# A change to a kernel

A Trainium2 kernel in raw Bass. Each change is traced through the code before it is run; then its result is given, and at the end why.

## The inputs

The reference program's inputs, by name, type and shape:

~~~text
x: float32 [64, 32, 256]
ctx_1024: float32 [64, 257, 256]
mask_Bx1xSxS2_bf0: bool [64, 1, 32, 257]
L0_xattn_q_w: float32 [256, 256]
L0_xattn_q_b: float32 [256]
L0_xattn_k_w: float32 [256, 256]
L0_xattn_k_b: float32 [256]
L0_xattn_v_w: float32 [256, 256]
L0_xattn_v_b: float32 [256]
L0_xattn_o_w: float32 [256, 256]
L0_xattn_o_b: float32 [256]
L0_attn_Wq: float32 [256, 256]
L0_attn_bq: float32 [256]
L0_attn_Wk: float32 [256, 256]
L0_attn_bk: float32 [256]
L0_attn_Wv: float32 [256, 256]
L0_attn_bv: float32 [256]
L0_attn_Wo: float32 [256, 256]
L0_attn_bo: float32 [256]
L0_ffn_weight: float8_e4m3fn [256, 256]
L0_ffn_weight_scale: float32 []
L0_ffn_bias: float32 [256]
L1_xattn_w_q: float32 [256, 256]
L1_xattn_b_q: float32 [256]
L1_xattn_w_k: float32 [256, 256]
L1_xattn_b_k: float32 [256]
L1_xattn_w_v: float32 [256, 256]
L1_xattn_b_v: float32 [256]
L1_xattn_w_o: float32 [256, 256]
L1_xattn_b_o: float32 [256]
L1_attn_gate_w1: float32 [256, 64]
L1_attn_gate_b1: float32 [64]
L1_attn_gate_w2: float32 [64, 32]
L1_attn_gate_b2: float32 [32]
L1_attn_U_w: float32 [256, 32]
L1_attn_V_w: float32 [256, 32]
L1_attn_conv_w: float32 [256, 3]
L1_attn_out_w: float32 [32, 256]
L1_attn_out_b: float32 [256]
L1_ffn_router_w: float32 [256, 8]
L1_ffn_router_b: float32 [8]
L1_ffn_sw1: float32 [256, 512]
L1_ffn_sb1: float32 [512]
L1_ffn_sw2: float32 [512, 256]
L1_ffn_sb2: float32 [256]
L1_ffn_rw1: float32 [8, 256, 512]
L1_ffn_rb1: float32 [8, 512]
L1_ffn_rw2: float32 [8, 512, 256]
L1_ffn_rb2: float32 [8, 256]
~~~

## The kernel

This version passes the check below. Parts that the changes do not touch are left out, as marked.

~~~python
from contextlib import ExitStack
import numpy as np
import concourse.bass as bass
from concourse import mybir
F32 = mybir.dt.float32
F32R = mybir.dt.float32r
BF16 = mybir.dt.bfloat16
I32 = mybir.dt.int32
U8 = mybir.dt.uint8
FP8 = mybir.dt.float8e4
ALU = mybir.AluOpType
ACT = mybir.ActivationFunctionType
AX = mybir.AxisListType
B, S, D = 64, 32, 256
SK = 257
SP = SK + SK % 2
P = 128
NT = B * S // P
BT = P // S
H, DH = 16, 16
G = H // BT
DO = DH + 1
L = BT
LAST = 32
KC = D // P
U = 4
R, GH = 32, 64
E, HID = 8, 512
HM = HID // P
TG = 4
TOP = 2
SLOTS = (TOP * B * S + E * (P - 1)) // P
# ... lines 33 to 36 left out
def build(nc, a):
    with ExitStack() as ctx:
        def sb(name, shape, dt=F32):
# ... lines 40 to 43 left out
        def x1_sb(name, shape, dt=F32):
# ... lines 45 to 48 left out
        psum = ctx.enter_context(nc.psum_tensor("psum", [P, 8, 512], F32))
        x = sb("x", [P, NT, D])
        ln_rstd = sb("ln_rstd", [P, NT])
        ident = sb("ident", [P, P])
# ... lines 53 to 64 left out
        def hold(eng, semaphore, count):
            if eng not in passed:
                passed[eng] = sem(f"passed_{len(passed)}")
            eng.wait_ge(semaphore, count)
            eng.sem_inc(passed[eng], 1)
# ... lines 70 to 82 left out
        def pool_rstd(pool, stats, count, g):
# ... lines 84 to 88 left out
            own = slice(g * U, (g + 1) * U)
# ... lines 90 to 143 left out
        def small_tensor(pe):
# ... lines 145 to 149 left out
            def step(n, live):
# ... lines 151 to 181 left out
                if live(0):
                    t, u = n(0)
                    c = layer(t)
                    kv = sm_cT if c.cross else sm_xT
# ... lines 186 to 199 left out
                    nc.tensor.matmul(psum[:, QK + t % 2, :], bias_pick[:], c.b_parts[:], start=False, stop=True,
                                     skip_group_check=True).then_inc(sm["qk_done"], 1)
                if live(0):
                    t, u = n(0)
                    c = layer(t)
                    kv = sm_cT if c.cross else sm_xT
# ... lines 206 to 281 left out
        def small_vector(dve):
            def bias(c):
# ... lines 284 to 288 left out
            def step(n, live):
# ... lines 290 to 360 left out
                if live(2):
                    t, u = n(2)
                    dve.wait_ge(sm["exp_ready"], t + 1)
                    if t >= U:
                        dve.wait_ge(sm["pv_done"], t - U + 1)
                    nc.vector.transpose(sm_pT[:, u, :], sm_p[:, u, :]).then_inc(sm["pT_ready"], 1)
# ... lines 367 to 374 left out
        def pool_bias(pool, norm_ready, x_biased, bias_ready, b_o):
            pool.wait_ge(bias_ready, 1)
            with pool.Fori(0, NT) as t:
                pool.wait_ge(norm_ready, t + 1)
                nc.gpsimd.tensor_tensor(x[:, t, :], x[:, t, :], b_o, ALU.add).then_inc(x_biased, 1)
        def small_bias(eng, c):
            def split(ins):
                ins.then_inc(sm["bias_split"], 1)
                split.count += 1
                eng.wait_ge(sm["bias_split"], split.count)
            split.count = 6 * smalls.index(c)
            low = slice(2 * S, P)
            eng.wait_ge(c.qk_bias_loaded, 16)
# ... lines 388 to 393 left out
        def small_pool(pool):
            for g in range(NT // U):
                pool_rstd(pool, x_stats, U * (g + 1), g)
                if g == 0:
                    pool.wait_ge(consts_loaded, 16 * 5)
                    nc.gpsimd.tensor_copy(bias_pick[:], bias_rows[:].broadcast_to([P, P])).then_inc(consts_cast, 1)
                    nc.gpsimd.tensor_copy(ident_b[:], ident[:]).then_inc(consts_cast, 1)
                    nc.gpsimd.tensor_copy(causal_b[:], causal[:]).then_inc(consts_cast, 1)
            for t in range(len(smalls) * NT):
# ... lines 403 to 406 left out
                nc.gpsimd.tensor_tensor(x[:, r, :], x[:, r, :], c.b_o[:], ALU.add).then_inc(sm["x_biased"], 1)
# ... lines 408 to 414 left out
                if t == 23:
                    pool.wait_ge(x1["last_high"], 1)
                    nc.gpsimd.tensor_tensor(x1_cls[1][:], x1_cl[:], x1_cls[0][:].bitcast(F32), ALU.subtract).then_inc(x1["last_split"], 1)
# ... lines 418 to 448 left out
        def ffn_magic(dve, i):
            for u in range(U):
                if i > 0:
                    dve.wait_ge(f8["q_ready"], U * (i - 1) + u + 1)
# ... lines 453 to 459 left out
        def ffn_outputs(dve, i):
            dve.wait_ge(f8["total_ready"], i + 1)
            for u in range(U):
                t = U * i + u
                dve.wait_ge(f8["out_done"], U * i + 2 * (u // 2 + 1))
                dve.wait_ge(f8["x_biased"], t + 1)
# ... lines 466 to 469 left out
        def ffn_vector(dve):
# ... lines 471 to 473 left out
            for i in range(ROUNDS):
# ... lines 475 to 479 left out
                for u in range(U):
                    dve.wait_ge(f8["added"], U * i + u + 1)
                    nc.vector.tensor_tensor(f8_q[:, u, :], f8_xn[:, i % 2, u, :], f8_magic[:, u, :], ALU.subtract).then_inc(f8["q_ready"], 1)
            x1_context(dve, 0, 0)
            ffn_outputs(dve, ROUNDS - 1)
        def ffn_pool(pool):
            pool.wait_ge(f8["w_ready"], 1)
            pool_rstd(pool, sm["stats_ready"], NT + 3 * U, 2)
            for i in range(ROUNDS):
# ... lines 489 to 494 left out
                for u in range(U):
                    t = U * i + u
                    pool.wait_ge(f8["norm_ready"], t + 1)
                    nc.gpsimd.tensor_tensor(x[:, t, :], x[:, t, :], f8_bias[:], ALU.add).then_inc(f8["x_biased"], 1)
# ... lines 499 to 502 left out
        def ffn_tensor(pe, i):
            pe.wait_ge(f8["w_ready"], 1)
            for v in range(PAIRS):
                pe.wait_ge(f8["q_ready"], U * i + 2 * v + 2)
# ... lines 507 to 513 left out
            for v in range(PAIRS):
# ... lines 515 to 517 left out
                for u in range(2 * v, 2 * v + 2):
                    for k in range(KC):
                        mm = nc.tensor.matmul(fed(u), f8_qT[:, u, k, :], f8_w[:, k, :], start=(k == 0), stop=(k == KC - 1),
                                              skip_group_check=True)
# ... lines 522 to 528 left out
        def ffn_scalar(act):
            def scale(i):
                act.wait_ge(f8["inv_ready"], i + 1)
                for u in range(U):
                    v = f8_xn[:, i % 2, u, :]
                    nc.scalar.activation(v, v, ACT.Identity, scale=f8_inv[:, u:u + 1]).then_inc(f8["scaled"], 1)
# ... lines 535 to 537 left out
            for i in range(ROUNDS):
                if i + 1 < ROUNDS:
                    scale(i + 1)
                for v in range(PAIRS):
# ... lines 542 to 544 left out
                    nc.scalar.activation(f8_qT[:, 2 * v:2 * v + 2, :, :].rearrange("p u k s -> p (u k s)"),
                                         psum[:, v, :].bitcast(BF16)[:, 0:2 * D], ACT.Copy).then_inc(f8["qT_ready"], 2)
# ... lines 547 to 564 left out
        x1_bk = x1_sb("x1_bk", [P, KC])
        x1_bv = x1_sb("x1_bv", [P, KC, P])
        x1_bo = x1_sb("x1_bo", [P, D])
        x1_ctx = x1_sb("x1_ctx", [P, KC, BT * SP])
        x1_cl = x1_sb("x1_cl", [P, KC, NT * LAST])
        x1_cls = [x1_sb(f"x1_cl{n}", [P, KC, NT * LAST], F32R) for n in ("h", "l")]
        x1_vl = x1_sb("x1_vl", [P, NT // U, D])
        x1_mask8 = x1_sb("x1_mask8", [P, BT * SK], U8)
        x1_wks = [x1_sb(f"x1_wk{n}", [P, KC, D], F32R) for n in ("h", "l")]
        x1_wvs = [x1_sb(f"x1_wv{n}", [P, KC, D], F32R) for n in ("h", "l")]
        row_pick = x1_sb("row_pick", [P, D])
        half_scale = x1_sb("half_scale", [P, 2])
# ... lines 577 to 584 stand in the diff
            pe.wait_ge(x1["weights_loaded"], 16 * 9)
            pe.wait_ge(sm["o_ready"], len(smalls) * NT)
            for k in range(KC):
                mm = nc.tensor.matmul(psum[:, 6, 0:D], x1_bv[:, k, :], x1_wo[:, k, :], start=(k == 0), stop=(k == KC - 1))
# ... lines 589 to 591 left out
        def x1_last_values(pe):
            pe.wait_ge(x1["last_split"], 1)
            pe.wait_ge(x1["w_split"], 4)
            for g in range(NT // U):
# ... lines 596 to 598 left out
                mm.then_inc(x1["vl_done"], 1)
        def x1_last_scalar(act):
            for v in range(PAIRS):
                act.wait_ge(x1["vl_done"], 2 * (v + 1))
                nc.scalar.activation(x1_vl[:, 2 * v:2 * v + 2, :].rearrange("p g c -> p (g c)"), psum[:, 4 + v, :],
                                     ACT.Copy).then_inc(x1["vl_ready"], 2)
        def queries_tensor(pe, i):
            if i == 0:
                pe.wait_ge(x1["vl_ready"], NT // U)
# ... lines 608 to 619 left out
            for m in range(KC):
                if i > 0:
                    pe.wait_ge(x1["q_ready"], KC * (i - 1) + m + 1)
# ... lines 623 to 634 left out
        def queries_scalar(act, i):
            if i > 0:
                act.wait_ge(x1["q_done"], KC * i)
            for v in range(PAIRS):
                act.wait_ge(x1["xT_done"], PAIRS * i + v + 1)
                nc.scalar.activation(x1_xT[:, :, v * 2 * P:(v + 1) * 2 * P].rearrange("p k (u s) -> p k u s", u=2),
                                     psum[:, 4 + v, :].rearrange("p (u k s) -> p k u s", u=2, k=KC), ACT.Copy).then_inc(x1["xT_ready"], 1)
            for m in range(KC):
                act.wait_ge(x1["q_done"], KC * i + m + 1)
                nc.scalar.activation(x1_qT[:, m, i * U * P:(i + 1) * U * P], psum[:, 6 + m, :], ACT.Identity,
                                     bias=x1_bq[:, m:m + 1]).then_inc(x1["q_ready"], 1)
        def context_high(act, t, par, k):
            act.wait_ge(x1["ctx_loaded"], 16 * (t + 1))
            nc.scalar.activation(x1_cs[par][0][:, k, :], x1_ctx[:, k, :], ACT.Copy).then_inc(x1["ctx_high"], 1)
# ... lines 649 to 674 stand in the diff
                    tile(t, t % 2, t > 0, t < NT, t < NT - 1)
                return
            tile(0, 0, False, True, True)
            with eng.Fori(0, (NT - 2) // 2) as i:
# ... lines 679 to 682 left out
        def exact(out, pairs, first, last, **kw):
            for n, (v, w) in enumerate(pairs):
                mm = nc.tensor.matmul(out, v, w, start=(first and n == 0), stop=(last and n == len(pairs) - 1), **kw)
            return mm
        def parts(v, w):
# ... lines 688 to 736 stand in the diff
                    pe.wait_ge(x1["max_ready"], J * t + G * b)
                for m in range(KC):
                    for rg in range(G):
                        rows = slice(32 * rg, 32 * rg + 32)
# ... lines 741 to 775 stand in the diff
                    mm = nc.tensor.matmul(psum[S * j:S * (j + 1), 7, 0:D], x1_plT[rows, j * S:(j + 1) * S], x1_vlbd[rows, (t - 1) // U, j, :],
                                          start=False, stop=True, skip_group_check=True)
# ... lines 778 to 805 stand in the diff
                    mix_turn(pe, 0)
                tile(t, *rest)
# ... lines 808 to 848 stand in the diff
                        if b == 0:
                            dve.wait_ge(x1["mask_ready"], 1 + t + 1)
                        hold(dve, x1["scores_done"], BT * t + b + 1)
                        for rg in range(G):
                            n = column(b, rg)
                            if before or b > 0:
                                hold(dve, x1["exp_ready"], J * t + G * (b - 1) + rg + 1)
                            nc.vector.tensor_tensor_reduce(out=x1_s[:, rg, :], in0=psum[:, 2 + rg, 0:SK], in1=x1_mask[par][:, b, :], scale=1.0,
                                                           scalar=-2 * MASKED, op0=ALU.add, op1=ALU.min,
                                                           accum_out=x1_nmax[:, par, n:n + 1]).then_inc(x1["max_ready"], 1)
                    if b == 0 and before:
                        dve.wait_ge(x1["exp_ready"], J * t)
                        nmax, rinv = x1_nmax[:, 1 - par, :], x1_rinv[:]
                        nc.vector.tensor_scalar(x1_void[:], nmax, 1e10, 0.0, ALU.mult, ALU.mult)
# ... lines 863 to 896 stand in the diff
            dve.wait_ge(x1["stats_ready"], NT)
        def x1_pool_weights(pool):
            pool.wait_ge(x1["weights_loaded"], 16 * 9)
            for w, (high, low) in ((x1_wk, x1_wks), (x1_wv, x1_wvs)):
# ... lines 901 to 903 left out
        def x1_context(eng, t, par):
            high, low = x1_cs[par]
            eng.wait_ge(x1["ctx_high"], KC * (t + 1))
            eng.tensor_tensor(low[:], x1_ctx[:], high[:].bitcast(F32), ALU.subtract).then_inc(x1["ctx_split"], 1)
        def x1_queries(pool, t, par):
            if isinstance(t, int) and t == 0:
                pool.wait_ge(tables_loaded, 16 * 3)
                pool.wait_ge(x1["q_ready"], KC)
            for half in range(2):
                for m in range(KC):
                    ins = nc.gpsimd.tensor_tensor(x1_qs[:, par, m, :, half * S:(half + 1) * S],
                                                  x1_qT[:, m, bass.ds(t * P, P)].rearrange("p (b s) -> p b s", s=S),
                                                  half_scale[:, half:half + 1].unsqueeze(2).broadcast_to([P, BT, S]), ALU.mult)
            ins.then_inc(x1["q_spread"], 1)
        def last_rows(pool):
            pool.wait_ge(x1["vl_ready"], NT // U)
            shape = [P, 2, BT, 2 * DH]
            for g in range(NT // U):
# ... lines 922 to 928 stand in the diff
            pool.wait_ge(x1["bias_ready"], 1)
            pool.wait_ge(x1["norm_ready"], NT)
            pool.wait_ge(x1["q_ready"], KC * NT // U)
            def tile(t, par, before, own, after):
                if after:
                    if before:
                        pool.wait_ge(x1["scores_done"], BT * t + 1)
                    x1_context(pool, t + 1, 1 - par)
                    x1_queries(pool, t + 1, 1 - par)
                if own:
                    row = x[:, bass.ds(t, 1), :].rearrange("p o c -> p (o c)")
                    nc.gpsimd.tensor_tensor(row, row, x1_bo[:], ALU.add).then_inc(x1["x_biased"], 1)
# ... lines 941 to 961 left out
        def mix_vector(dve):
# ... lines 963 to 966 left out
            def convolve(i):
                dve.wait_ge(mx["xT_ready"], U * (i + 1))
                for n, (j, to, source) in enumerate(((0, slice(1, S), slice(0, S - 1)), (2, slice(0, S - 1), slice(1, S)))):
                    for k in range(KC):
                        if n > 0:
                            dve.wait_ge(mx["conv_part"], KC * i + k + 1)
                        rows = lambda v: v[i % 2][:, k, :].rearrange("p (b s) -> p b s", s=S)
# ... lines 974 to 1007 left out
        def mix_tensor(pe):
            pe.wait_ge(mx["weights_loaded"], 16 * 7)
            pe.wait_ge(mx["one_ready"], 2)
            for i in range(ROUNDS):
# ... lines 1012 to 1035 left out
                for v in range(PAIRS):
                    for n in range(2):
                        u = 2 * v + n
                        mm = nc.tensor.matmul(mixed(v)[:, n * D:(n + 1) * D], mx_glob[:, u * P:(u + 1) * P], mx_wo[:], start=False, stop=True,
                                              skip_group_check=True)
                    mm.then_inc(mx["out_done"], 2)
        def mix_normalise(act, i):
            group_ready(act, "mix1", i)
            for u in range(U):
                t = U * i + u
                nc.scalar.activation(sm_xn[:, u, :], x[:, t, :], ACT.Identity, bias=ln_shift[:, t:t + 1],
                                     scale=ln_rstd[:, t:t + 1]).then_inc(mx["norm_ready"], 1)
        def mix_scalar(act):
            nc.scalar.preload_act_table(ACT.Sigmoid)
            act.wait_ge(mx["weights_loaded"], 16 * 7)
            def take(i):
                if i > 1:
                    act.wait_ge(mx["y_ready"], KC * (i - 1))
                for v in range(PAIRS):
                    act.wait_ge(mx["xT_done"], U * i + 2 * v + 2)
                    source = turned(v).rearrange("p (u k s) -> p k u s", u=2, k=KC)
                    own = slice(v * 2 * P, (v + 1) * 2 * P)
                    nc.scalar.activation(mx_xT[i % 2][:, :, own].rearrange("p k (u s) -> p k u s", u=2), source, ACT.Copy)
                    for k in range(KC):
                        ins = nc.scalar.activation(mx_y[i % 2][:, k, own].rearrange("p (u s) -> p u s", u=2), source[:, k], ACT.Copy,
# ... lines 1061 to 1064 left out
            for i in range(ROUNDS):
                act.wait_ge(mx["huv_done"], i + 1)
                nc.scalar.activation(mx_h[:], psum[0:GH, 1, :], ACT.Relu, bias=mx_b1[:, 0:1]).then_inc(mx["h_ready"], 1)
# ... lines 1068 to 1070 left out
                nc.scalar.activation(mx_gate[on_u, :], psum[on_u, 3, :], ACT.Sigmoid, bias=mx_b2[on_u, 0:1]).then_inc(mx["gate_ready"], 1)
# ... lines 1072 to 1077 left out
        def back_pool(pool):
            pool_rstd(pool, x1["stats_ready"], NT, ROUNDS - 1)
            for g in range(NG):
# ... lines 1081 to 1083 left out
                for u in range(U):
                    t = U * g + u
                    ready(pool, "norm_ready", t + 1)
                    nc.gpsimd.tensor_tensor(x[:, t, :], x[:, t, :], me_b2[:], ALU.add).then_inc(me["x_biased"], 1)
# ... lines 1088 to 1100 left out
        def ready(eng, name, n):
            eng.wait_ge(me[name], (NT if name in used or name in later else 2 * NT if name in early else 0) + n)
# ... lines 1103 to 1105 left out
        me_rows = nc.dram_tensor("moe1_rows", (NT * P, D), F32).ap()
# ... lines 1107 to 1142 left out
        def moe_take(act, g, v):
            n = PAIRS * g + v
            ready(act, "xT_done", n + 1)
            nc.scalar.activation(me_xT[:, :, n * 2 * P:(n + 1) * 2 * P].rearrange("p k (u s) -> p k u s", u=2),
                                 turned_tokens().rearrange("p (u k s) -> p k u s", u=2, k=KC),
                                 ACT.Copy).then_inc(me["xT_ready"], 1)
        def moe_exp(act):
            nc.scalar.preload_act_table(ACT.Exp)
            act.wait_ge(me["logits_read"], 1)
            nc.scalar.activation(me_pr[:], me_pr[:], ACT.Exp).then_inc(me["exp_ready"], 1)
        def moe_gates(dve):
# ... lines 1154 to 1157 left out
            nc.vector.tensor_tensor(me_pr[:], me_pr[:], me_st[:].unsqueeze(2).broadcast_to(wide), ALU.subtract).then_inc(me["logits_read"], 1)
            dve.wait_ge(me["exp_ready"], 1)
# ... lines 1160 to 1175 left out
        def moe_slots(dve):
            ready(dve, "counted", 1)
            wide = [P, E, NT]
            before, count = (counts(k).rearrange("p (e t) -> p e t", e=E) for k in range(2))
# ... lines 1180 to 1197 left out
            place = [P, TOP * NT, SLOTS]
            nc.vector.tensor_tensor(me_at, me_high[:].unsqueeze(2).broadcast_to(place),
                                    me_first[:].unsqueeze(1).broadcast_to(place), ALU.is_equal).then_inc(me["high_ready"], 1)
# ... lines 1201 to 1212 left out
        def tokens_here(c):
            here = [P, NT, P]
            n = slice(c * NT, (c + 1) * NT)
            nc.vector.tensor_tensor(me_here[:, n, :], me_low[:, n].unsqueeze(2).broadcast_to(here),
                              me_lane[:].unsqueeze(1).broadcast_to(here), ALU.is_equal).then_inc(me["here_ready"], 1)
        def moe_list(dve):
            ready(dve, "listed", 1)
            row, tile = (psum[:, 7, v * SLOTS:(v + 1) * SLOTS] for v in range(2))
# ... lines 1221 to 1226 left out
            nc.vector.tensor_scalar(me_token[:], me_goal[:], B * S - 1, None, ALU.bitwise_and).then_inc(me["list_ready"], 1)
# ... lines 1228 to 1320 left out
        def down_high(act, part):
# ... lines 1322 to 1324 left out
            for e in W2_ORDER[part * E // 2:(part + 1) * E // 2]:
                nc.scalar.activation(me_w2h[:, e, :], me_w[:, e, 1, :], ACT.Copy).then_inc(me["w2_high"], 1)
# ... lines 1327 to 1334 left out
        def slot_tensor(pe):
# ... lines 1336 to 1339 left out
            def turn(i):
                pe.wait_ge(row_loaded[i % SB], 16 * (i // SB + 1))
                if i >= 2:
                    ready(pe, "sT_ready", i - 1)
                for k in range(KC):
                    mm = nc.tensor.transpose(psum[:, 4 + i % 2, k * P:(k + 1) * P], me_row[:, i % SB, k * P:(k + 1) * P], ident[:])
                mm.then_inc(me["sT_done"], 1)
            turn(0)
            e = expert_of(pe, 0)
            for i in range(SLOTS + 1):
# ... lines 1350 to 1361 left out
                if i > 0:
# ... lines 1363 to 1367 left out
                    for m in range(HM):
                        cols = slice(m * D, (m + 1) * D)
# ... lines 1370 to 1374 left out
                own = e
                if i + 1 < SLOTS:
                    e = expert_of(pe, i + 1)
        def slot_scalar(act):
            def turn(i):
                ready(act, "sT_done", i + 1)
                if i >= 2:
                    ready(act, "s_up_done", i - 1)
                nc.scalar.activation(me_sT[:, i % 2].rearrange("p k s -> p (k s)"), psum[:, 4 + i % 2, 0:D], ACT.Copy).then_inc(me["sT_ready"], 1)
# ... lines 1384 to 1386 left out
            for i in range(SLOTS):
# ... lines 1388 to 1393 left out
                for m in range(HM):
                    ins = nc.scalar.activation(me_hT[:, i % 2, m, :], psum[:, i % 2, m * P:(m + 1) * P], ACT.Gelu,
                                               bias=me_eb1[:, bass.ds(e, 1), m:m + 1].rearrange("p e m -> p (e m)"))
# ... lines 1397 to 1400 left out
                nc.scalar.activation(me_hTh[:, i % 2], me_hT[:, i % 2], ACT.Copy).then_inc(me["s_h_high"], 1)
        def slot_vector(dve):
# ... lines 1403 to 1405 left out
            def up_weights(i):
# ... lines 1407 to 1409 left out
                nc.vector.tensor_copy(me_up[i % 2], me_w[:, bass.ds(e, 1), 0, :].rearrange("p e c -> p (e c)")).then_inc(me["up_w_ready"], 1)
# ... lines 1411 to 1436 left out
        def moe_pool(pool):
            ready(pool, "list_ready", 1)
            pool.wait_ge(me["rows_written"], 16 * NG)
            def gather(i):
                if i >= SB:
                    ready(pool, "sT_done", i - SB + 1)
                nc.gpsimd.indirect_dma_start(me_row[:, i % SB, :], None, me_rows,
                                             bass.IndirectOffsetOnAxis(me_token[:, i:i + 1], 0)).then_inc(row_loaded[i % SB], 16)
# ... lines 1445 to 1452 left out
        def moe_sync(sp):
# ... lines 1454 to 1464 left out
            rows = me_rows.rearrange("(t p) c -> p t c", p=P)
            for gr in range(NG):
                ready(sp, "norm_ready", TG * (gr + 1))
                sp.dma_start(rows[:, TG * gr:TG * (gr + 1), :], me_xn[:, TG * gr:TG * (gr + 1), :]).then_inc(me["rows_written"], 16)
# ... lines 1469 to 1482 left out
        with Scratch() as scratch:
# ... lines 1484 to 1514 left out
            sm_pT = scratch("sm_pT", [P, U, H * S])
            sm_o = scratch("sm_o", [P, U, D])
            sm_oT = scratch("sm_oT", [P, U, KC, P])
        with Scratch() as scratch:
            x1_p = scratch("x1_p", [P, J, SK])
            x1_k = scratch("x1_k", [P, 2, KC, SP])
            x1_s = scratch("x1_s", [P, G, SK])
            x1_xT = scratch("x1_xT", [P, KC, U * P])
            x1_qT = scratch("x1_qT", [P, KC, NT * P])
# ... lines 1524 to 1539 stand in the diff
            mx_gate = scratch("mx_gate", [GH + R, U * P])
            mx_sum = scratch("mx_sum", [GH + R, U * P])
            mx_gu = scratch("mx_gu", [GH + R, U * P])
            mx_glob = scratch("mx_glob", [GH + R, U * P])
        x1_weights.close()
# ... lines 1545 to 1719 left out
        def _(pool):
            pool.sem_inc(x1["mask_ready"], 1)
# ... lines 1722 to 1731 left out
def layout(inputs):
    f = {k: np.asarray(v) for k, v in inputs.items()}
    out = {}
    rows = lambda w: np.ascontiguousarray(w.reshape(KC, P, -1).transpose(1, 0, 2))
# ... lines 1736 to 1748 left out
    for name, q, k, v, o, perm in (
# ... lines 1750 to 1757 left out
        out[f"{name}_w_qkv"] = rows(np.concatenate([w[0][:, perm], w[1][:, perm], w[2]], axis=1))
        out[f"{name}_w_o"] = rows(w[3])
        out[f"{name}_b_qk"] = wide(np.concatenate([b[0][perm], b[1][perm]]))
        out[f"{name}_b_v"] = np.ascontiguousarray(np.broadcast_to(b[2].reshape(KC, P).T[:, :, None], (P, KC, P)))
        out[f"{name}_b_o"] = wide(b[3])
    out["ffn0_w"] = rows(f["L0_ffn_weight"].view(np.uint8).T).reshape(P, KC * D)
    out["ffn0_ws"] = np.ascontiguousarray(np.broadcast_to(f["L0_ffn_weight_scale"].reshape(1, 1), (P, 1)))
    out["ffn0_bias"] = wide(f["L0_ffn_bias"])
    by_lane = np.array([P * m + 32 * rg + DH * half + d for m in range(2) for half in range(2) for rg in range(G) for d in range(DH)])
# ... lines 1767 to 1773 stand in the diff
    out["xattn1_bv"] = np.ascontiguousarray(np.broadcast_to(f["L1_xattn_b_v"][by_pair].T[:, :, None], (P, KC, P)))
    out["xattn1_bo"] = wide(f["L1_xattn_b_o"])
    out["mix1_w"] = rows(np.concatenate([f["L1_attn_gate_w1"], f["L1_attn_U_w"], f["L1_attn_V_w"]], axis=1))
    out["mix1_b1"] = f["L1_attn_gate_b1"].reshape(GH, 1)
    out["mix1_w2"] = f["L1_attn_gate_w2"]
    out["mix1_b2"] = f["L1_attn_gate_b2"].reshape(R, 1)
    out["mix1_conv"] = rows(f["L1_attn_conv_w"])
    out["mix1_wo"] = np.concatenate([f["L1_attn_out_b"][None], np.zeros((GH - 1, D), np.float32), f["L1_attn_out_w"]])
    w1 = np.concatenate([f["L1_ffn_rw1"], f["L1_ffn_sw1"][None]]).reshape(E + 1, KC, P, HID).transpose(0, 2, 1, 3)
    w2 = np.concatenate([f["L1_ffn_rw2"], f["L1_ffn_sw2"][None]]).reshape(E + 1, HM, P, D).transpose(0, 2, 1, 3)
# ... lines 1784 to 1826 left out
~~~

## The check

Each version is built for the chip and then run in the instruction-level simulator with its race detector on. The run must end, and the outputs must be finite and agree with the reference within bounds. A version can fail by a data race, a semaphore race, a deadlock, NaN or inf, wrong values, a read of memory that it has not written, or a refusal by the build. The simulator fills memory that was never written with NaN and refuses most reads of bytes that still belong to an earlier tile.

## Change 1, to the kernel above

~~~diff
--- before.py
+++ after.py
@@ -577,8 +577,8 @@
         x1 = {s: sem(f"xattn1_{s}") for s in (
             "weights_loaded", "bias_product", "bias_ready", "norm_ready", "xT_done", "xT_ready", "q_done", "q_ready",
             "w_split", "ctx_loaded", "ctx_high", "ctx_split", "mask_loaded", "mask_ready",
-            "q_spread", "kv0_done", "kv1_done", "kv0_free", "kv1_free", "scores_done",
-            "max_ready", "exp_ready", "pT_done", "pT_ready", "pv_done", "last_done", "vlbd_ready", "rinv_ready", "last_high", "last_split", "vl_done", "vl_ready",
+            "q_spread", "k0_done", "k1_done", "k0_free", "k1_free", "vT_done", "vT_free", "scores_done",
+            "max_ready", "exp_ready", "pT_ready", "pv_done", "last_done", "vlbd_ready", "rinv_ready", "last_high", "last_split", "vl_done", "vl_ready",
             "heads_ready", "oT_ready", "x_biased", "stats_ready")}
         J = BT * G
         def x1_bias_product(pe):
@@ -649,26 +649,25 @@
         def mask(act, t, par):
             act.wait_ge(x1["mask_loaded"], 16 * (t + 1))
             nc.scalar.activation(x1_mask[par][:].rearrange("p b s -> p (b s)"), x1_mask8[:], ACT.Copy, scale=-MASKED).then_inc(x1["mask_ready"], 1)
-        PIECES = [("plT", 0, -1), ("k0", 1, 0), ("k1", 1, 0), ("v", 1, 0),
-                  ("k0", 2, 0), ("k1", 2, 0), ("v", 2, 0), ("out", 0, -1),
-                  ("k0", 3, 0), ("k1", 3, 0), ("v", 3, 0),
-                  ("k0", 0, 1), ("k1", 0, 1), ("v", 0, 1)]
-        LEAD = 11
+        PIECES = [("plT", 0, -1), ("k0", 1, 0), ("k1", 1, 0), ("k0", 2, 0), ("k1", 2, 0), ("out", 0, -1),
+                  ("k0", 3, 0), ("k1", 3, 0), ("k0", 0, 1), ("k1", 0, 1)]
+        LEAD = 8
         CB = BT // 2
+        KB = SK // S
         def column(b, rg):
             return (rg // CB) * 2 * BT + b * CB + rg % CB
-        def kv_bank(n):
+        def k_bank(n):
             return psum[:, n % 2, :]
         def place(kind, b=0):
             return next(n for n, (k, bb, _) in enumerate(PIECES) if (k, bb) == (kind, b))
-        def kv_count(n, t):
+        def k_count(n, t):
             return len(PIECES) // 2 * (t + 1) + n // 2 - (LEAD // 2 - 1)
-        def kv_free(eng, n, t):
-            eng.wait_ge(x1[f"kv{n % 2}_free"], kv_count(n, t))
-        def kv_done(eng, n, t):
-            eng.wait_ge(x1[f"kv{n % 2}_done"], kv_count(n, t))
-        def kv_taken(eng, n, t):
-            eng.wait_ge(x1[f"kv{n % 2}_free"], kv_count(n, t) + 1)
+        def k_free(eng, n, t):
+            eng.wait_ge(x1[f"k{n % 2}_free"], k_count(n, t))
+        def k_done(eng, n, t):
+            eng.wait_ge(x1[f"k{n % 2}_done"], k_count(n, t))
+        def k_taken(eng, n, t):
+            eng.wait_ge(x1[f"k{n % 2}_free"], k_count(n, t) + 1)
         def x1_tiles(eng, tile):
             if eng in (nc.tensor, nc.gpsimd):
                 for t in range(NT + 1):
@@ -688,49 +687,53 @@
             return ((v[0], w[0]), (v[0], w[1]), (v[1], w[0]))
         def x1_first_pieces(pe):
             pe.wait_ge(x1["w_split"], 4)
-            for k in ((LEAD - 1) % 2, 0, 1):
-                pe.sem_inc(x1[f"kv{k}_free"], 1)
-            pe.sem_inc(x1[f"kv{(LEAD - 1) % 2}_done"], 1)
+            for k in range(2):
+                pe.sem_inc(x1[f"k{k}_free"], 1)
             for n in range(LEAD, len(PIECES)):
                 x1_piece(pe, n, -1, 1, True)
         def x1_piece(pe, n, t, par, there):
             kind, b, whose = PIECES[n]
-            kv_free(pe, n, t)
-            if kind == "none" or not there:
-                pe.sem_inc(x1[f"kv{n % 2}_done"], 1)
-                pe.sem_inc(x1[f"kv{n % 2}_free"], 1)
+            k_free(pe, n, t)
+            if not there:
+                pe.sem_inc(x1[f"k{n % 2}_done"], 1)
+                pe.sem_inc(x1[f"k{n % 2}_free"], 1)
                 return
-            ct = x1_cs[(par + 1) % 2 if whose == 1 else par]
-            out = kv_bank(n)
-            if kind == "k0" and b == 0:
-                pe.wait_ge(x1["ctx_split"], t + 1 + 1)
+            out = k_bank(n)
             if kind in ("k0", "k1"):
+                ct = x1_cs[(par + 1) % 2 if whose == 1 else par]
+                if kind == "k0" and b == 0:
+                    pe.wait_ge(x1["ctx_split"], t + 1 + 1)
                 m = slice(int(kind[1]) * P, int(kind[1]) * P + P)
                 for k in range(KC):
                     mm = exact(out[:, 0:SP], parts([w[:, k, m] for w in x1_wks], [c[:, k, b * SP:(b + 1) * SP] for c in ct]),
                                k == 0, k == KC - 1)
-            elif kind == "v":
-                for c0 in range(2):
-                    cols = slice(b * SP + c0 * P, b * SP + (c0 + 1) * P)
-                    for k in range(KC):
-                        mm = exact(out[:, c0 * D:(c0 + 1) * D], parts([c[:, k, cols] for c in ct], [w[:, k, :] for w in x1_wvs]),
-                                   k == 0, k == KC - 1, skip_group_check=True)
             elif kind == "plT":
+                pe.wait_ge(x1["exp_ready"], J * t)
                 low = LAST * ((t - 1) % U)
                 mm = nc.tensor.matmul(out[low:low + J, 0:P], x1_p[:, :, SK - 1], ident[:], start=True, stop=True, skip_group_check=True)
             elif kind == "out":
-                pe.wait_ge(x1["oT_ready"], t + 1 + whose)
+                pe.wait_ge(x1["oT_ready"], t)
                 for k in range(KC):
                     mm = nc.tensor.matmul(out[:, 0:D], x1_oT[:, k * P:(k + 1) * P], x1_wo[:, k, :],
                                           start=(k == 0), stop=(k == KC - 1))
-            mm.then_inc(x1[f"kv{n % 2}_done"], 1)
+            mm.then_inc(x1[f"k{n % 2}_done"], 1)
+        def x1_values_turned(pe, n, ct):
+            b = n % BT
+            if n > 0:
+                pe.wait_ge(x1["vT_free"], n)
+            for m in range(KC):
+                for k in range(KC):
+                    mm = exact(psum[:, 6, m * D:(m + 1) * D], parts([w[:, k, m * P:(m + 1) * P] for w in x1_wvs],
+                                                                   [c[:, k, b * SP:b * SP + D] for c in ct]),
+                               k == 0, k == KC - 1, skip_group_check=True)
+            mm.then_inc(x1["vT_done"], 1)
         def x1_tensor(pe):
             pe.wait_ge(f8["x_updated"], NT)
             def piece(n, t, par, there):
                 x1_piece(pe, n, t, par, there)
             def scores(t, par, b):
                 for m in range(KC):
-                    kv_taken(pe, place(f"k{m}", b), t - (b == 0))
+                    k_taken(pe, place(f"k{m}", b), t - (b == 0))
                 if b == 0:
                     pe.wait_ge(x1["q_spread"], t + 1)
                 if not (isinstance(t, int) and t + b == 0):
@@ -741,35 +744,25 @@
                         mm = nc.tensor.matmul(psum[2 * S * m:2 * S * (m + 1), 2 + rg, 0:SK], x1_qs[rows, par, m, b, :],
                                               x1_k[rows, b % 2, m, 0:SK], start=True, stop=True, skip_group_check=True)
                 mm.then_inc(x1["scores_done"], 1)
-            def turn(t, b, c):
-                n = 2 * BT * t + 2 * b + c
-                if t + b + c == 0:
-                    pe.wait_ge(x1["q_ready"], KC * NT // U)
-                pe.wait_ge(x1["exp_ready"], J * t + G * b + CB * (c + 1))
-                if not (isinstance(n, int) and n == 0):
-                    pe.wait_ge(x1["pT_ready"], n)
-                for r in range(CB):
-                    for k in range(2):
-                        mm = nc.tensor.transpose(psum[:, 6, (2 * r + k) * P:(2 * r + k + 1) * P],
-                                                 x1_p[:, column(b, CB * c + r), k * P:(k + 1) * P], ident[:])
-                mm.then_inc(x1["pT_done"], 1)
-            def values(t, b, c):
-                pe.wait_ge(x1["pT_ready"], 2 * BT * t + 2 * b + c + 1)
-                if c == 0:
-                    kv_taken(pe, place("v", b), t - (b == 0))
-                    if b == 0 and not (isinstance(t, int) and t == 0):
-                        pe.wait_ge(x1["heads_ready"], t)
-                for r in range(CB):
-                    rg = CB * c + r
+            def values(t, b):
+                i = BT * t + b
+                pe.wait_ge(x1["pT_ready"], 2 * (i + 1))
+                pe.wait_ge(x1["vT_free"], i + 1)
+                if b == 0 and t > 0:
+                    pe.wait_ge(x1["heads_ready"], t)
+                for rg in range(G):
                     n = column(b, rg)
-                    for k in range(2):
+                    c, r = rg // CB, rg % CB
+                    for kb in range(KB):
                         for j in range(L):
-                            mm = nc.tensor.matmul(psum[S * j:S * (j + 1), 7, n * DH:(n + 1) * DH], x1_pT[:, c, r, k, j * S:(j + 1) * S],
-                                                  x1_v[:, b % 2, k, (j * G + rg) * DH:(j * G + rg + 1) * DH],
-                                                  start=(b == 0 and rg == 0 and k == 0), stop=False, skip_group_check=True)
+                            own = slice(S * j, S * (j + 1))
+                            mm = nc.tensor.matmul(psum[own, 7, n * DH:(n + 1) * DH], x1_pT[own, b % 2, c, r, kb, :],
+                                                  x1_v[own, b % 2, c, kb, r * DH:(r + 1) * DH],
+                                                  start=(b == 0 and rg == 0 and kb == 0), stop=False, skip_group_check=True)
                 mm.then_inc(x1["pv_done"], 1)
             def last_key(t):
-                kv_taken(pe, place("plT"), t)
+                k_taken(pe, place("plT"), t)
+                pe.wait_ge(x1["pv_done"], BT * t)
                 pe.wait_ge(x1["vlbd_ready"], (t - 1) // U + 1)
                 rows = slice(LAST * ((t - 1) % U), LAST * ((t - 1) % U + 1))
                 for j in range(L):
@@ -778,28 +771,24 @@
                 mm.then_inc(x1["last_done"], 1)
             def tile(t, par, before, own, after):
                 for b in range(BT):
+                    here = own if b < BT - 1 else after
+                    if b == 0:
+                        piece(place("plT"), t, par, before)
                     if own:
                         scores(t, par, b)
-                    if b == 0:
-                        piece(0, t, par, before)
-                        if before:
-                            values(t - 1, BT - 1, 1)
-                    elif own:
-                        values(t, b - 1, 1)
-                    here = own if b < BT - 1 else after
+                    if b > 0 and own or b == 0 and before:
+                        values(t - (b == 0), (b - 1) % BT)
                     k = place("k0", (b + 1) % BT)
                     piece(k, t, par, here)
                     if b == 0 and before:
                         last_key(t)
                     piece(k + 1, t, par, here)
-                    if own:
-                        turn(t, b, 0)
-                    piece(k + 2, t, par, here)
+                    if here:
+                        x1_values_turned(pe, BT * t + b + 1, x1_cs[par if b < BT - 1 else 1 - par])
                     if b == 1:
                         piece(place("out"), t, par, before)
-                    if own:
-                        turn(t, b, 1)
-                        values(t, b, 0)
+            pe.wait_ge(x1["q_ready"], KC * NT // U)
+            x1_values_turned(pe, 0, x1_cs[0])
             def tile_or_turn(t, *rest):
                 if t == NT:
                     pe.wait_ge(x1["max_ready"], J * NT)
@@ -808,41 +797,49 @@
             x1_tiles(pe, tile_or_turn)
         def x1_scalar(act):
             nc.scalar.preload_act_table(ACT.Exp)
-            def take_values(n, t):
-                b = PIECES[n][1]
-                kv_done(act, n, t)
-                nc.scalar.activation(x1_v[:, b % 2, :, :].rearrange("p c n -> p (c n)"), kv_bank(n),
-                                     ACT.Copy).then_inc(x1[f"kv{n % 2}_free"], 1)
-            take_values(place("v", 0), -1)
+            def take_keys(b, t):
+                for m in range(KC):
+                    n = place(f"k{m}", b)
+                    k_done(act, n, t)
+                    nc.scalar.activation(x1_k[:, b % 2, m, :], k_bank(n)[:, 0:SP], ACT.Identity,
+                                         bias=x1_bk[:, m:m + 1]).then_inc(x1[f"k{n % 2}_free"], 1)
+            take_keys(0, -1)
             def tile(t, par, before, own, after):
                 for b in range(BT):
                     if b == 0 and before:
                         n = place("plT")
-                        kv_done(act, n, t)
-                        nc.scalar.activation(x1_plT[:], kv_bank(n)[:, 0:P], ACT.Copy).then_inc(x1[f"kv{n % 2}_free"], 1)
+                        k_done(act, n, t)
+                        nc.scalar.activation(x1_plT[:], k_bank(n)[:, 0:P], ACT.Copy).then_inc(x1[f"k{n % 2}_free"], 1)
                     if own:
                         for rg in range(G):
                             n = column(b, rg)
                             act.wait_ge(x1["max_ready"], J * t + G * b + rg + 1)
                             nc.scalar.activation(x1_p[:, n, :], x1_s[:, rg, :], ACT.Exp, bias=x1_nmax[:, par, n:n + 1], scale=-1.0,
                                                  accum_out=x1_sum[:, par, n:n + 1]).then_inc(x1["exp_ready"], 1)
+                    if own if b < BT - 1 else after:
+                        take_keys((b + 1) % BT, t)
                     if not after and own and b == 2:
                         mix_normalise(act, 0)
                     if after and b in (0, 1):
                         context_high(act, t + 1, 1 - par, b)
                     if after and b == 2:
                         mask(act, t + 1, 1 - par)
-                    if own if b < BT - 1 else after:
-                        take_values(place("v", (b + 1) % BT), t)
             x1_tiles(act, tile)
         def x1_vector(dve):
-            def take_keys(b, t):
-                for m in range(KC):
-                    n = place(f"k{m}", b)
-                    kv_done(dve, n, t)
-                    nc.vector.tensor_scalar(x1_k[:, b % 2, m, :], kv_bank(n)[:, 0:SP], x1_bk[:, m:m + 1], None,
-                                            ALU.add).then_inc(x1[f"kv{n % 2}_free"], 1)
-            take_keys(0, -1)
+            def take_values(t, b):
+                i = BT * t + b
+                dve.wait_ge(x1["vT_done"], i + 1)
+                if not (isinstance(i, int) and i < 2):
+                    dve.wait_ge(x1["pv_done"], i - 1)
+                nc.vector.transpose(x1_v[:, b % 2].rearrange("p c k r -> p (c k r)"), psum[:, 6, :]).then_inc(x1["vT_free"], 1)
+            def turn(t, b, c):
+                i = BT * t + b
+                n = column(b, CB * c)
+                hold(dve, x1["exp_ready"], J * t + G * b + CB * (c + 1))
+                if not (isinstance(i, int) and i < 2):
+                    dve.wait_ge(x1["pv_done"], i - 1)
+                nc.vector.transpose(x1_pT[:, b % 2, c].rearrange("p r k s -> p r (k s)"), x1_p[:, n:n + CB, 0:KB * S]).then_inc(x1["pT_ready"], 1)
+            take_values(0, 0)
             def tile(t, par, before, own, after):
                 for b in range(BT):
                     if own:
@@ -863,34 +860,30 @@
                         nc.vector.reciprocal(rinv, x1_sum[:, 1 - par, :]).then_inc(x1["rinv_ready"], 1)
                         dve.wait_ge(x1["rinv_ready"], 2 * t - 1)
                         nc.vector.tensor_tensor(rinv, rinv, x1_void[:], ALU.add).then_inc(x1["rinv_ready"], 1)
-                    if own if b < BT - 1 else after:
-                        take_keys((b + 1) % BT, t)
+                    if own:
+                        turn(t, b, 0)
                     if b == 0 and before:
                         dve.wait_ge(x1["rinv_ready"], 2 * t)
                         dve.wait_ge(x1["last_done"], t)
                         nc.vector.tensor_tensor(x1_o[:].rearrange("p (n d) -> p n d", d=DH),
                                                 psum[:, 7, 0:D].rearrange("p (n d) -> p n d", d=DH),
                                                 x1_rinv[:].unsqueeze(2).broadcast_to([P, J, DH]), ALU.mult).then_inc(x1["heads_ready"], 1)
-                    for c in range(2):
-                        if b == 1 and c == 1 and before:
-                            n = place("out")
-                            kv_done(dve, n, t)
-                            hold(dve, x1["x_biased"], t)
-                            row = x[:, bass.ds(t - 1, 1), :].rearrange("p o c -> p (o c)")
-                            nc.vector.tensor_tensor(row, kv_bank(n)[:, 0:D], row, ALU.add).then_inc(x1[f"kv{n % 2}_free"], 1)
-                        if not own:
-                            continue
-                        n = 2 * BT * t + 2 * b + c
-                        dve.wait_ge(x1["pT_done"], n + 1)
-                        if not (isinstance(n, int) and n < 2):
-                            dve.wait_ge(x1["pv_done"], n - 1)
-                        nc.vector.tensor_copy(x1_pT[:, c].rearrange("p r k s -> p (r k s)"), psum[:, 6, :]).then_inc(x1["pT_ready"], 1)
+                    if b == 1 and before:
+                        n = place("out")
+                        k_done(dve, n, t)
+                        hold(dve, x1["x_biased"], t)
+                        row = x[:, bass.ds(t - 1, 1), :].rearrange("p o c -> p (o c)")
+                        nc.vector.tensor_tensor(row, k_bank(n)[:, 0:D], row, ALU.add).then_inc(x1[f"k{n % 2}_free"], 1)
+                    if own:
+                        turn(t, b, 1)
+                    if own if b < BT - 1 else after:
+                        take_values(t, b + 1)
                     if b == 0 and before:
                         dve.wait_ge(x1["heads_ready"], t)
                         nc.vector.transpose(x1_oT[:], x1_o[:]).then_inc(x1["oT_ready"], 1)
                     if b == BT - 1 and before:
                         n = place("out")
-                        hold(dve, x1[f"kv{n % 2}_free"], kv_count(n, t) + 1)
+                        hold(dve, x1[f"k{n % 2}_free"], k_count(n, t) + 1)
                         nc.vector.bn_stats(bn_out[:, bass.ds(t - 1, 1), :].rearrange("p o c -> p (o c)"),
                                            x[:, bass.ds(t - 1, 1), :].rearrange("p o c -> p (o c)")).then_inc(x1["stats_ready"], 1)
             x1_tiles(dve, tile)
@@ -922,7 +915,7 @@
                 for j in range(L):
                     ins = nc.gpsimd.tensor_tensor(
                         x1_vlbd[:, g, j, :].rearrange("p (c b r) -> p c b r", c=2, b=BT),
-                        x1_vl[:, g, j * 2 * 2 * DH:(j + 1) * 2 * 2 * DH].rearrange("p (c r) -> p c r", c=2).unsqueeze(2).broadcast_to(shape),
+                        x1_vl[:, g, :].rearrange("p (c j r) -> p c j r", c=2, j=L)[:, :, j, :].unsqueeze(2).broadcast_to(shape),
                         row_pick[:].rearrange("p (c b r) -> p c b r", c=2, b=BT), ALU.mult)
                 ins.then_inc(x1["vlbd_ready"], 1)
         def x1_pool(pool):
@@ -1524,16 +1517,16 @@
             x1_mask = [scratch(f"x1_mask{n}", [P, BT, SK], BF16) for n in range(2)]
             x1_cs = [[scratch(f"x1_ctx{par}{n}", [P, KC, BT * SP], F32R) for n in ("h", "l")] for par in range(2)]
             x1_qs = scratch("x1_qs", [P, 2, KC, BT, 2 * S])
-            x1_v = scratch("x1_v", [P, 2, 2, D])
+            x1_v = scratch("x1_v", [P, 2, 2, KB, 2 * DH])
             x1_vlbd = scratch("x1_vlbd", [P, NT // U, L, D])
             x1_nmax = scratch("x1_nmax", [P, 2, J])
             x1_sum = scratch("x1_sum", [P, 2, J])
             x1_rinv = scratch("x1_rinv", [P, J])
             x1_void = scratch("x1_void", [P, J])
-            x1_pT = scratch("x1_pT", [P, 2, 2, 2, P])
             x1_plT = scratch("x1_plT", [P, P])
             x1_o = scratch("x1_o", [P, D])
             x1_oT = scratch("x1_oT", [P, D])
+            x1_pT = scratch("x1_pT", [P, 2, 2, 2, KB, S])
         with Scratch() as scratch:
             mx_xT, mx_y = ([scratch(f"mx_{v}{n}", [P, KC, U * P]) for n in range(2)] for v in ("xT", "y"))
             mx_h = scratch("mx_h", [GH, U * P])
@@ -1767,7 +1760,8 @@
     by_pair = by_lane.reshape(4, 2, 2 * DH).transpose(1, 0, 2).reshape(KC, P)
     for n in "qk":
         out[f"xattn1_w{n}"] = rows(f[f"L1_xattn_w_{n}"].T)
-    out["xattn1_wv"] = rows(f["L1_xattn_w_v"].T[:, by_lane])
+    by_block = by_lane.reshape(4, 2, 2 * DH).transpose(1, 0, 2).reshape(-1)
+    out["xattn1_wv"] = rows(f["L1_xattn_w_v"].T[:, by_block])
     out["xattn1_wo"] = np.ascontiguousarray(f["L1_xattn_w_o"].T[by_pair].transpose(1, 0, 2))
     out["xattn1_bq"] = np.ascontiguousarray(f["L1_xattn_b_q"].reshape(KC, P).T)
     out["xattn1_bk"] = np.ascontiguousarray(f["L1_xattn_b_k"].reshape(KC, P).T)
~~~

### Trace

1. Hunks, in order.
 - Semaphores: kv*, pT_done go; k*, vT_done, vT_free come.
 - PIECES shrinks from 14 to 10 entries, LEAD=8, new KB=8; the ring stays on banks 0/1.
 - `x1_first_pieces`, `x1_piece`: no "v"; plT gains an `exp_ready` wait.
 - `x1_values_turned`: V transposed into bank 6.
 - `values`: 32-row tiles into bank 7; `last_key` waits on `pv_done`.
 - PE tile order: plT now precedes scores; turns leave PE.
 - ACT takes keys into x1_k; DVE takes values into x1_v and transposes x1_p into x1_pT.
 - `last_rows` view, x1_v and x1_pT shapes, x1_pT moved to the end, wv columns reordered.

2. Ring counts. `k_count(n,t)` = 5(t+1)+n//2-3. For n=8 and n=9 at t=-1 it is 1, met by one initial `sem_inc` per bank. ACT's take raises free to 2. Then n=0 and n=1 at t=0 need 2. Absent plT at t=0 lifts free0 to 3, and n=2 needs 5+1-3=3. The issue order is 0, 1, 2, 3, 4, 5, 6 to 9, which matches the list. The counts agree, and each increment on a bank follows the preceding one through `k_free`.

3. Value layout. G=4, BT=4, J=16. `by_block` orders columns (c, j, r·d). Bank 6 holds, for m=c, partition 32j+rd against 256 keys. The 32×32 transpose gives x1_v[32j+key', c, kb, rd], which is what `x1_v[own, b % 2, c, kb, r * DH:(r + 1) * DH]` reads. x1_pT[32j+key', c, r, kb, s] matches the scores rows 32j+s. `last_rows` reads (c j r), the same order. Eight blocks cover keys 0 to 255 and plT covers key 256. The values are right.

4. Row tiles into bank 7. Value j uses row tile j and quadrant j, so quadrants differ between j. `last_key` uses row tile (t-1)%4 into every quadrant, and the Trainium skill's PSUM page reports a collision for different row tiles of one tiling mode into one bank × quadrant. Is that open? `pe.wait_ge(x1["pv_done"], BT * t)` closes it before, and `heads_ready`, which follows `last_done`, closes it after. Starts at b=0, rg=0, kb=0 clear each quadrant; the other columns then overwrite first and accumulate later.

5. Bank 6 and slots. vT(n) waits `vT_free`≥n; `take_values` i waits `vT_done`≥i+1 and `pv_done`≥i-1, which covers the slot two back. `turn` uses the same bound for x1_pT. `q_ready`≥8 precedes vT(0) and clears the query use of banks 6 and 7. VectorE may read fp32 PSUM. The skill does not say whether the transpose accepts the 3-D operand with row stride 257; the shapes agree at [P,2,256].

6. x1_k and contexts. ACT writes x1_k[(b+1)%2] after exps of b, hence after scores b, hence after scores b-1. x1_cs[1-par] is rewritten only after scores(t,0), which PE issues after vT(4(t-1)+3); MATMULs complete in program order. Both hold.

7. Deadlock. Middle tile t, b=0: PE plT needs exps of t-1; scores; values(t-1,3) needs turns and `vT_free`=4t, given in tile t-1. k0(1) then `last_key` needs ACT's plT copy, which ACT does first. k1(1), then vT(4t+1) needs 4t+1, also given already. DVE heads wait `last_done`, already reachable. At b=1 "out" needs bank 1 from k0(2), taken by ACT after exps whose maxes DVE issued before its wait on out. At t=NT absent pieces increment both semaphores. No cycle appears.

8. x1_p within the phase. DVE now reads x1_p in `turn`. The next tile's exp waits on `max_ready` from a later DVE instruction, on a strict FIFO queue, so tile-to-tile reuse is ordered. What orders the last reads against the next phase?

9. End of the phase. x1_p is the first tensor of its Scratch block, 16·257·4=16448 bytes. mx_xT0, mx_xT1, mx_y0, mx_y1 are first in the following block, 4096 bytes each. Scratch itself is left out; if blocks share a base, as their grouping by phase implies, mx_y0 is bytes 8192 to 12288. Column 7 of x1_p is bytes 7196 to 8224. `column(3,1)`=7, so `turn(15,3,0)` reads columns 6 and 7, keys 0 to 255, to byte 8220. Bytes 8192 to 8220 overlap mx_y0.

10. Writer: ACT's `take(0)`, after `xT_done`. PE issues `mix_turn(pe, 0)` at t=NT after `max_ready`≥J·NT, before tile(NT). All those maxes precede `turn(15,3,0)` on DVE, so they say nothing of that read. ACT's other gate is `k_done` for plT at t=16; PE issues it after `exp_ready`≥256, an ACT count. PE waits for `pT_ready`=128 only in values(15,3), after plT. No DVE turn enters ACT's history. Formerly the readers were PE transposes ahead of plT, so plT's completion ordered them; removing them removed that order.

11. Could take(0) be held elsewhere? `mx["weights_loaded"]` is a DMA count whose issue conditions are left out. take(1) covers the remaining overlap (columns 4 to 7, 12 to 15), but its PE transposes come after values(15,3), so that part is ordered. Column 7's tail alone remains.

12. Weighing. Arithmetic, ring and deadlock checks close. The space hardly changes: x1_v and x1_pT each stay 1024 floats per partition. The remaining fault is DVE's read of x1_p in `turn(15,3,0)` against ACT's write of mx_y0, which no printed line orders, conditional on the Scratch base. The forecast is a data race, with a pass quite possible if the unseen lines separate them.

Verdict before the run: it fails with a data race (chance of passing: 45 in 100).

### Result

The version failed with a data race.

~~~text
RaceCondition: Single-core race (core 0)
WRITE(mx_y0) without proper synchronization with prior op READ(x1_p) which is DVE instruction #1394, but this WRITE is only synchronized with DVE instructions through #1393.
Prior Instruction I-23925 : DVE StreamTranspose wait:S[xattn1_pv_done]>=62 out=[dt.float32@x1_pT_set+1024:[[2048, 128], [1, 512]]] in=[dt.float32@x1_p_set+1542:[[4112, 128], [257, 2], [1, 256]]]  update:S[xattn1_pT_ready]++1
Current Instruction I-20185 : ACT Activation out=[dt.float32@mx_y0_set:[[1024, 128], [1, 256]]] in=[dt.float32@psum_set+2048:[[4096, 128], [256, 2], [1, 128]], 0, dt.float32@mx_conv_set+1:[[6, 128], [1, 1]], 0] func=ActivationFunctionType.Copy 
~~~

## Trying a fix

Steps 9 and 10 found it. Offset 1542 is 6·257 and `pv_done`>=62 is i-1 at i=63, so DVE #1394 is `turn(15,3,0)`; ACT's `mx_y0` write is in `take(0)`. ACT itself must wait for the turns: the count 128 covers every column.

~~~diff
--- before.py
+++ after.py
@@ -1041,4 +1041,5 @@
         def mix_scalar(act):
             nc.scalar.preload_act_table(ACT.Sigmoid)
+            act.wait_ge(x1["pT_ready"], 2 * BT * NT)
             act.wait_ge(mx["weights_loaded"], 16 * 7)
             def take(i):
~~~

All 128 turns now precede every ACT write in the mix phase. The last turns need exps that ACT has already issued and `pv_done` 62 from PE, so the wait should close no cycle; DVE alone makes the printed increments of `pT_ready`, in order. The risk is a later fault: `x1_pT` actually doubled to 2048 floats, contrary to step 12, and ACT now reads `x1_bk`, so left-out loads over either may lack an order. A pass is more likely. Chance of passing: 75 in 100.

The patched version passed the check.

The pass confirms that the wait cures this race, closes no cycle and hides no second fault that the check sees; the patched version was not run on a chip. On step 9's assumed base, count 127 would do for `take(0)`; 128 adds one turn and keeps the whole change. The forecast's "every ACT write in the mix phase" is false: `mix_normalise(act, 0)` runs before the wait. Its "left-out loads" were a guess.

## Why change 1 failed

The deciding rule is in the Trainium skill's architecture page: engines run in parallel, and unsynchronised access to one memory is a real hazard. A count reached by earlier instructions of an engine says nothing of its next read. Before the change PE read `x1_p` ahead of plT, and matmuls complete in program order, so the plT hand-over covered the reads. On step 9's assumed base, a chip could overwrite keys 249 to 255 of column 7 before `turn(15,3,0)` reads them, if DVE lagged (timing not run).

The trace in hindsight. The forecast of a data race was right, by the reported cause; steps 9 and 10 decided it.

Step 10 is false in "No DVE turn enters ACT's history": `values(15,2)` waits for `pT_ready`=126 and precedes plT on PE, so only the two turns of (15,3) are missing.

Step 12 is false in "x1_v and x1_pT each stay 1024 floats per partition": x1_pT goes from 2·2·2·128=1024 to 2·2·2·8·32=2048; x1_v does stay at 1024.

Step 9's shared Scratch base was a guess; the run confirms that the two tensors overlap, though no addresses are printed. Step 11's doubt is settled too: the unseen lines before `weights_loaded` give no sufficient order. Its claim about `take(1)` rests on left-out lines, and `take(1)` does not cover all the remaining overlap: on the same assumed base `mx_h` starts at byte 16384, under the last 64 bytes of column 15. The patched version's wait precedes those writes as well.

To carry over. When a read moves from one engine to another, check the last trip's read against the first write of the next phase's buffer at the same bytes, and find a wait that counts that read or something ordered after it. A count that only earlier instructions of its engine reach is not enough.
